# Normalised projection with residual, then integer-rounded gated feed-forward over 8192 tokens

A Trainium2 kernel in raw Bass, and a series of changes to it. Each change is traced through the code, then its result is given.

The kernel keeps 64 token tiles of 128 rows resident in `xs` and passes over them in three phases, each written as a body for a pair of 512-token groups and run by `pairs`: first pair, a `Fori` loop, last pair. Phase 1 normalises each tile on ScalarE, transposes and multiplies it on TensorE with the operand split into high and low halves, and adds the residual on VectorE, which also gathers the next group's statistics and the row sums and maxima of the new tile. Phase 2 rounds the normalised tiles to integers, forms the gated product and spills all of it but the last group's to `h_dram`; phase 3 reloads it, rounds it, multiplies by the down weights and adds the result back before the store. Order between engines, and between dependent instructions of one engine, comes from counting semaphores whose targets in the phases are mostly computed from tile, group or chunk numbers, while PSUM banks and small buffers alternate by parity.

## The inputs

The reference program's inputs, by name, type and shape:

~~~text
x: float32 [4, 2048, 512]
ctx_2048: float32 [4, 77, 1024]
mask_BxS2_if0: int32 [4, 77]
L0_xattn_W_in: float32 [512, 512]
L0_xattn_b_in: float32 [512]
L0_xattn_g_res: float32 [512]
L0_xattn_g_init: float32 [1024]
L0_ffn_clip_x: float32 [1]
L0_ffn_clip_down: float32 [1]
L0_ffn_w_gate: float32 [1408, 512]
L0_ffn_w_up: float32 [1408, 512]
L0_ffn_w_down: float32 [512, 1408]
~~~

## The kernel

This version passes the check below. Parts that the changes do not touch are left out, as marked.

~~~python
import math
from contextlib import ExitStack
import numpy as np
import concourse.bass as bass
from concourse import mybir
F32 = mybir.dt.float32
F16 = mybir.dt.float16
BF16 = mybir.dt.bfloat16
I32 = mybir.dt.int32
ALU = mybir.AluOpType
ACT = mybir.ActivationFunctionType
AX = mybir.AxisListType
P = 128
BATCH, SEQ, D = 4, 2048, 512
DG = 1024
NP = 77
INNER = 1408
TILES = BATCH * SEQ // P
GT = 4
GROUPS = TILES // GT
GTOK = GT * P
KC = D // P
IC = INNER // P
PAIRS = GROUPS // 2
PT = 2 * GT
PARTS = ((0, 4), (4, 8), (8, IC))
LN_EPS, RMS_EPS, EPSILON = 1e-5, 1e-5, 1e-3
QMAX = 127.0
MAGIC = 1.5 * 2.0 ** 23
X_UP = 2.0 ** 11
W_TOP = 256.0
HOT = 2.0 ** 15
TAB_TOP = X_UP * W_TOP / HOT
def at_least(eng, sem, value):
    if not isinstance(value, int) or value > 0:
        eng.wait_ge(sem, value)
def build(nc, x_in, ctx_in, lens_in, w_in, b_in, g_res, g_init, clip_x, clip_down, w_gate, w_up, w_down, out):
    x_v = x_in.rearrange("b s d -> (b s) d").rearrange("(g p j) d -> g p (j d)", g=GROUPS, p=P)
    out_v = out.rearrange("b s d -> (b s) d").rearrange("(g p j) d -> g p (j d)", g=GROUPS, p=P)
    h_dram = nc.dram_tensor("h_spill", [GROUPS, P, IC * GTOK], F32).ap()
    es = ExitStack()
    with es:
        def sb(name, shape, dt):
            return es.enter_context(nc.sbuf_tensor(name, shape, dt))
        def sem(name):
            return es.enter_context(nc.semaphore(name))
        xs = sb("xs", [P, TILES * D], F32)
        x2 = xs[:, :].rearrange("p (t d) -> p t d", d=D)
        wgu = sb("wgu", [P, 2 * KC * INNER], BF16)
# ... lines 50 to 56 left out
        def view(lo, n_bytes, dt):
            return work[:, lo // 4:(lo + n_bytes) // 4].bitcast(dt)
        whi = view(0, 4096, F16).rearrange("p (k e) -> p k e", k=KC)
        wlo = view(4096, 4096, F16).rearrange("p (k e) -> p k e", k=KC)
        hot = view(8192, 16384, F16)[0:NP, :].rearrange("q (g p j) -> q g p j", g=GROUPS, j=GT)
        hot_b = view(8192, 16384, F16)[0:NP, :].rearrange("q (b t) -> q b t", b=BATCH)
        tabhi = view(24576, 4096, F16)[0:NP, :].rearrange("q (b e) -> q b e", b=BATCH)
# ... lines 64 to 76 left out
        def scratch(lo, n_bytes, dt):
            return xs[:, lo // 4:(lo + n_bytes) // 4].bitcast(dt)
# ... lines 79 to 99 left out
        def small(name, n, dt=F32):
            return sb(name, [P, n], dt)
        nm2 = small("nm2", TILES)
        ssq = small("ssq", TILES)
        msq = small("msq", TILES)
        r2 = small("r2", TILES)
        bq = small("bq", TILES)
        t64 = view(32768, 256, F32)
        wmax = scratch(122624, 4 * (2 * IC + KC), F32)
# ... lines 109 to 119 left out
        nm = small("nm", 2 * GT)
        sum2 = small("sum2", PT)
        sc = small("sc", 24)
        gcol = small("gcol", KC)
# ... lines 124 to 128 left out
        NAMES = ("wtop", "wtop_all", "inv_m", "w_up", "tab_up", "down", "clipx", "clipd", "sigx", "sigd",
                 "xsq", "xsq_all", "xmax", "xscale", "xinv", "hmax", "hmax_all", "hscale", "hinv", "tmp", "tmp2")
        def s(name, n=1):
            k = NAMES.index(name)
            return sc[:, k:k + n]
        bank = [es.enter_context(nc.psum_tensor(f"bank{i}", [P, 512], F32)) for i in range(8)]
        psT, psO, psSq = bank[0:2], bank[2:4], bank[4:6]
        psG, psU, psX = bank[0:2], bank[2:4], bank[4:6]
        (par_in, ctx_loaded, win_loaded, consts_made, pool_step, dve_step, act_step, w_turned, w_taken, lens_ready,
         ends_done, ctx_squared, ctx_var, ctx_std, ctx_normed, dep_done, dep_taken, ge_ready, counted, hot_done,
         clips_exp, to_reduce, reduced, w_scaled, whi_done, tab_scaled, tabhi_done, wt_turned, wt_taken,
         inv_ready, shifted, nat_ready, sdrow_done, sdrow_taken, scratch_free) = [sem(n) for n in (
            "par_in ctx_loaded win_loaded consts_made pool_step dve_step act_step w_turned w_taken lens_ready "
            "ends_done ctx_squared ctx_var ctx_std ctx_normed dep_done dep_taken ge_ready counted hot_done "
            "clips_exp to_reduce reduced w_scaled whi_done tab_scaled tabhi_done wt_turned wt_taken "
            "inv_ready shifted nat_ready sdrow_done sdrow_taken scratch_free").split()]
        raw_loaded = [sem(f"raw_loaded{i}") for i in range(3)]
        x_loaded = [sem("x_loaded_even"), sem("x_loaded_odd")]
        (stats_done, aggr_done, var_ready, std_ready, rr_done, norm_ready, xn_done, turned, hi_done, lo_done,
         mm_done, x2_done, mean_done, sq_done, max_done) = [sem(n) for n in (
            "stats_done aggr_done var_ready std_ready rr_done norm_ready xn_done turned hi_done lo_done "
            "mm_done x2_done mean_done sq_done max_done").split()]
        (xvar_ready, xstd_done, xmax_ready, xroot_done, xscale_ready, v_done, rnd_done, xq_done, xq_turned,
# ... lines 152 to 160 left out
        class At:
            def __init__(self, i):
                self.i = i
                self.static = isinstance(i, int)
            def tile(self, off):
                return PT * self.i + off
            def group(self, off):
                return 2 * self.i + off
            def chunk(self, off):
                return 2 * IC * self.i + off
            def col(self, off):
                t = self.tile(off)
                return slice(t, t + 1) if self.static else bass.ds(t, 1)
            def batch(self, off):
                return self.tile(off) // (SEQ // P)
            def loads(self, n):
                return self.i + (n + 1) // 2
            def has(self, off, unit, total):
                return not self.static or 0 <= unit * self.i + off < total
        def pairs(eng, body):
            body(At(0))
            with eng.Fori(1, PAIRS - 1) as i:
                body(At(i))
            body(At(PAIRS - 1))
        @block.sync
        def _(sp):
# ... lines 187 to 203 left out
            def load_x(at):
                for h in range(2):
                    at_least(sp, x_loaded[h], 16 * at.i)
                    sp.dma_start(xs[:, bass.ds(at.group(h) * (GT * D), GT * D)],
                                 x_v[at.group(h), :, :]).then_inc(x_loaded[h], 16)
            load_x(At(0))
            with sp.Fori(1, PAIRS) as i:
                load_x(At(i))
            def store_h(at):
                for h in range(2):
                    if at.static and at.group(h) == GROUPS - 1:
                        continue
                    for p, (c0, c1) in enumerate(PARTS):
                        sp.wait_ge(h_done, at.chunk(IC * h + c1))
                        sp.dma_start(h_dram[at.group(h), :, c0 * GTOK:c1 * GTOK],
                                     h2[:, c0:c1, :].rearrange("p c n -> p (c n)")).then_inc(h_stored[p], 16)
            pairs(sp, store_h)
            def load_h(group, b):
                for p, (c0, c1) in enumerate(PARTS):
                    yield lambda p=p, c0=c0, c1=c1: sp.dma_start(
                        hin[b][:, c0:c1, :].rearrange("p c n -> p (c n)"),
                        h_dram[group, :, c0 * GTOK:c1 * GTOK]).then_inc(h_loaded[b][p], 16)
            for p in range(3):
                sp.wait_ge(h_stored[p], 16 * (GROUPS - 1))
            sp.wait_ge(up_done, GROUPS * IC)
            for go in load_h(0, 1):
                go()
            def step(at):
                for h in range(2):
                    if at.has(h + 2, 2, GROUPS):
                        for p, go in enumerate(load_h(at.group(h + 1), h)):
                            sp.wait_ge(hr_done, 3 * at.group(h) + p + 1)
                            go()
                    if at.has(h - 1, 2, GROUPS):
                        store_out(at, h - 1)
            def store_out(at, off):
                sp.wait_ge(y_added, 4 * at.group(off) + 4)
                group = GROUPS - 1 if at.static and at.group(off) == 0 else at.group(off - 1)
                sp.dma_start(out_v[group, :, :], xs[:, bass.ds(group * (GT * D), GT * D)]).then_inc(
                    stored[off % 2], 16)
            pairs(sp, step)
            store_out(At(PAIRS), -1)
            for h in range(2):
                sp.wait_ge(stored[h], 16 * PAIRS)
        @block.gpsimd
        def _(pool):
# ... lines 250 to 277 left out
            for n, (one, every) in enumerate((("wtop", "wtop_all"), ("xsq", "xsq_all"), ("hmax", "hmax_all"))):
                pool.wait_ge(to_reduce, n + 1)
                nc.gpsimd.partition_all_reduce(s(every), s(one), P, bass.bass_isa.ReduceOp.max).then_inc(reduced, 1)
            def add_y(at):
                for m in range(PT):
                    t = TILES - GT + m if at.static and at.group(m // GT) == 0 else at.tile(m - GT)
                    pool.wait_ge(y_scaled, at.tile(m + 1))
                    nc.gpsimd.tensor_tensor(x2[:, t, :], x2[:, t, :], ys[:, m % GT, :], ALU.add).then_inc(y_added, 1)
            pairs(pool, add_y)
        @block.tensor
        def _(pe):
# ... lines 289 to 329 left out
            def turn(at, off):
                pe.wait_ge(xn_done, at.tile(off + 1))
                at_least(pe, lo_done, at.tile(off - 1))
                for k in range(KC):
                    last = nc.tensor.transpose(psT[off % 2][:, k * P:(k + 1) * P],
                                               xn[:, off % 2, k * P:(k + 1) * P], id32[:, :])
                last.then_inc(turned, 1)
            def product(at, off):
                z = off % 2
                ps = psO[z][:, :]
                pe.wait_ge(hi_done, at.tile(off + 1))
                at_least(pe, x2_done, at.tile(off - 1))
# ... lines 342 to 348 left out
                pe.wait_ge(lo_done, at.tile(off + 1))
# ... lines 350 to 352 left out
            def phase1(at):
                for m in range(PT):
                    if at.has(m + 1, PT, TILES):
                        turn(at, m + 1)
                    product(at, m)
            turn(At(0), 0)
            pairs(pe, phase1)
            def turn_xq(at, goff, jj):
                pe.wait_ge(xq_done, 2 * at.group(goff) + jj + 1)
                at_least(pe, xqT_done, 2 * at.group(goff) + jj - 1)
                ps = psX[jj][:, :].bitcast(BF16).rearrange("p (j k n) -> p j k n", j=2, k=KC)
                for j in range(2):
                    for k in range(KC):
                        last = nc.tensor.transpose(ps[:, j, k, :], xq[:, 2 * jj + j, k * P:(k + 1) * P], id16[:, :])
                last.then_inc(xq_turned, 1)
            def phase2(at):
                for h in range(2):
                    pe.wait_ge(xqT_done, 2 * at.group(h) + 2)
                    for c in range(IC):
# ... lines 372 to 381 left out
                        last.then_inc(up_done, 1)
                        if c in (4, 7) and at.has(h + 1, 2, GROUPS):
                            turn_xq(at, h + 1, (4, 7).index(c))
            turn_xq(At(0), 0, 0)
            turn_xq(At(0), 0, 1)
            pairs(pe, phase2)
            for c in range(KC):
# ... lines 389 to 392 left out
            def phase3(at):
                for h in range(2):
                    if at.static and at.i == 0 and h == 1:
                        pe.wait_ge(sdrow_taken, 1)
                    at_least(pe, y_scaled, at.tile(GT * (h - 1)))
# ... lines 398 to 409 left out
        def _(act):
# ... lines 411 to 421 left out
            def shift(w):
                act.wait_ge(inv_ready, w + 1)
                raw, tiles = ((raw_g, IC), (raw_u, IC), (raw_d, KC))[w]
                rows = raw.rearrange("p (c d) -> p c d", c=tiles)
                for c in range(tiles):
                    k = w * IC + c
                    last = nc.scalar.activation(rows[:, c, :], rows[:, c, :], ACT.Identity, scale=winv[:, k:k + 1],
                                                bias=magic[:, 0:1])
                last.then_inc(shifted, 1)
            shift(0)
            act.wait_ge(w_scaled, 1)
            nc.scalar.copy(whi.rearrange("p k e -> p (k e)"), wp).then_inc(whi_done, 1)
            act.wait_ge(tab_scaled, 1)
            nc.scalar.copy(tabhi.rearrange("q b e -> q (b e)"), dep).then_inc(tabhi_done, 1)
            shift(1)
            shift(2)
            n = 0
            for w in range(3):
                for c0 in range(0, IC, 2):
                    act.wait_ge(wt_turned, n + 1)
                    m = min(2, IC - c0)
                    ps = bank[6 + n % 2][:, :].bitcast(BF16).rearrange("p (c k i) -> p c k i", c=2, k=KC)
                    if w < 2:
                        to = wguT[:, w, :, c0 * P:(c0 + m) * P].rearrange("p k (c i) -> p c k i", c=m)
                        nc.scalar.copy(to, ps[:, 0:m]).then_inc(wt_taken, 1)
                    else:
                        nc.scalar.copy(wdT[:, c0:c0 + m, :], ps[:, 0:m].rearrange("p c k i -> p c (k i)")
                                       ).then_inc(wt_taken, 1)
                    n += 1
            def normalise(at, off):
                if off % GT == 0:
                    act.wait_ge(norm_ready, at.group(off // GT) + 1)
                at_least(act, turned, at.tile(off - 1))
                z, g = off % 2, off // GT % 2
                c = GT * g + off % GT
                nc.scalar.activation(xn[:, z, :], x2[:, at.tile(off), :], ACT.Identity, scale=rr[:, c:c + 1],
                                     bias=nm[:, c:c + 1]).then_inc(xn_done, 1)
            def high(at, off):
                act.wait_ge(turned, at.tile(off + 1))
                at_least(act, mm_done, at.tile(off - 1))
                z = off % 2
                nc.scalar.copy(hiT[:, z].rearrange("p k n -> p (k n)"), psT[z][:, :]).then_inc(hi_done, 1)
            def squares2(at, off):
                act.wait_ge(mean_done, at.tile(off + 1))
                at_least(act, max_done, at.tile(off - 1))
                t = at.tile(off)
                nc.scalar.activation(psSq[off % 2][:, :], x2[:, t, :], ACT.Square, bias=nm2[:, at.col(off)],
                                     accum_out=ssq[:, at.col(off)]).then_inc(sq_done, 1)
            def root(at, goff):
                z = goff % 2
                act.wait_ge(var_ready, at.group(goff) + 1)
                nc.scalar.activation(vv[:, GT * z:GT * z + GT], vv[:, GT * z:GT * z + GT], ACT.Sqrt
                                     ).then_inc(std_ready, 1)
            def phase1(at):
                for m in range(PT):
                    if at.has(m + 1, PT, TILES):
                        high(at, m + 1)
                    if at.has(m + 2, PT, TILES):
                        normalise(at, m + 2)
                    if at.has(m - 2, PT, TILES):
                        squares2(at, m - 2)
                    if m % GT == 1 and at.has(m // GT + 1, 2, GROUPS):
                        root(at, m // GT + 1)
            root(At(0), 0)
            normalise(At(0), 0)
            normalise(At(0), 1)
            high(At(0), 0)
            pairs(act, phase1)
            squares2(At(PAIRS), -2)
            squares2(At(PAIRS), -1)
            act.wait_ge(xvar_ready, 1)
            nc.scalar.activation(r2[:, :], t64[:, :], ACT.Sqrt).then_inc(xstd_done, 1)
            act.wait_ge(xmax_ready, 1)
            nc.scalar.activation(s("xmax"), s("xsq_all"), ACT.Sqrt).then_inc(xroot_done, 1)
            act.wait_ge(xscale_ready, 1)
            def scale_x(at, goff, j):
                at_least(act, rnd_done, 2 * at.group(goff) + j // 2)
                off = GT * goff + j
                nc.scalar.activation(v2[:, j % 2, :], x2[:, at.tile(off), :], ACT.Identity, scale=r2[:, at.col(off)],
                                     bias=bq[:, at.col(off)]).then_inc(v_done, 1)
            def take_xqT(at, goff, jj):
                act.wait_ge(xq_turned, 2 * at.group(goff) + jj + 1)
                ps = psX[jj][:, :].bitcast(BF16).rearrange("p (j k n) -> p j k n", j=2, k=KC)
                to = xqT[:, goff % 2, :, 2 * jj * P:2 * (jj + 1) * P].rearrange("p k (j n) -> p j k n", j=2)
                nc.scalar.copy(to, ps).then_inc(xqT_done, 1)
            def phase2(at):
                for h in range(2):
                    for c in range(IC):
                        n = h * IC + c
                        act.wait_ge(gate_done, at.chunk(n + 1))
                        at_least(act, h_done, at.chunk(n - 1))
                        nc.scalar.activation(sil[:, n % 2, :], psG[n % 2][:, :], ACT.Silu, scale=sgu[:, c:c + 1]
                                             ).then_inc(silu_done, 1)
                        if at.has(h + 1, 2, GROUPS):
                            if c in (0, 1, 3, 4):
                                scale_x(at, h + 1, (0, 1, 3, 4).index(c))
                            if c in (6, 9):
                                take_xqT(at, h + 1, (6, 9).index(c))
            for j in range(GT):
                scale_x(At(0), 0, j)
            take_xqT(At(0), 0, 0)
            take_xqT(At(0), 0, 1)
            pairs(act, phase2)
            act.wait_ge(hscale_ready, 1)
            def scale_h(at, h):
                for p, (c0, c1) in enumerate(PARTS):
                    if h % 2 or not (at.static and at.group(h) == 0):
                        act.wait_ge(h_loaded[h % 2][p], 16 * at.loads(h))
                    part = hin[h % 2][:, c0:c1, :].rearrange("p c n -> p (c n)")
                    nc.scalar.activation(part, part, ACT.Identity, scale=s("hinv"), bias=magic[:, 0:1]
                                         ).then_inc(hs_done, 1)
            def phase3(at):
                for h in range(2):
                    if at.has(h + 1, 2, GROUPS):
                        scale_h(at, h + 1)
            scale_h(At(0), 0)
            pairs(act, phase3)
        @block.vector
        def _(dve):
            steps = [0]
            def link(ins):
                steps[0] += 1
                ins.then_inc(dve_step, 1)
                dve.wait_ge(dve_step, steps[0])
# ... lines 546 to 586 left out
            link(nc.vector.scalar_tensor_tensor(s("wtop")[0:NP, :], first[0:NP, BATCH:BATCH + 1], 1.0 / X_UP,
                                                s("wtop")[0:NP, :], ALU.mult, ALU.max))
            nc.vector.tensor_scalar(s("wtop"), s("wtop"), 1e-30, None, ALU.max).then_inc(to_reduce, 1)
            dve.wait_ge(clips_exp, 1)
            link(nc.vector.tensor_scalar(s("sigx", 2), s("sigx", 2), 1.0, None, ALU.add))
            link(nc.vector.reciprocal(s("sigx", 2), s("sigx", 2)))
            link(nc.vector.tensor_scalar(s("sigx", 2), s("sigx", 2), 1.0 / QMAX, None, ALU.mult))
            def row_scales(w):
                dve.wait_ge(raw_loaded[w], 16)
                raw, tiles = ((raw_g, IC), (raw_u, IC), (raw_d, KC))[w]
                cols = slice(w * IC, w * IC + tiles)
                link(nc.vector.tensor_reduce(wmax[:, cols], raw.rearrange("p (c d) -> p c d", c=tiles), AX.X, ALU.max,
                                             apply_absolute_value=True))
                link(nc.vector.tensor_scalar(wscale[:, cols], wmax[:, cols], 1.0 / QMAX, None, ALU.mult))
                nc.vector.reciprocal(winv[:, cols], wscale[:, cols]).then_inc(inv_ready, 1)
            def integers(w):
                raw, nat = ((raw_g, nat_g), (raw_u, nat_u), (raw_d, nat_d))[w]
                dve.wait_ge(shifted, w + 1)
                if w:
                    dve.wait_ge(nat_ready, w)
                nc.vector.tensor_scalar(nat, raw, MAGIC, QMAX, ALU.subtract, ALU.min).then_inc(nat_ready, 1)
            row_scales(0)
            dve.wait_ge(reduced, 1)
            link(nc.vector.reciprocal(s("inv_m"), s("wtop_all")))
            link(nc.vector.tensor_scalar(s("w_up"), s("inv_m"), W_TOP, None, ALU.mult))
            nc.vector.tensor_scalar(s("down"), s("wtop_all"), 1.0 / (X_UP * W_TOP), None, ALU.mult)
            link(nc.vector.tensor_scalar(s("tab_up"), s("inv_m"), TAB_TOP, None, ALU.mult))
            nc.vector.tensor_scalar(wp, wp, s("w_up"), None, ALU.mult).then_inc(w_scaled, 1)
            nc.vector.tensor_scalar(dep, dep, s("tab_up")[0:NP, :], None, ALU.mult).then_inc(tab_scaled, 1)
            row_scales(1)
            row_scales(2)
            for b in range(BATCH):
                if b:
                    dve.wait_ge(counted, b)
                nc.vector.tensor_scalar(ge, iota_t, pos[:, b:b + 1], first[0:NP, b:b + 1], ALU.is_ge, ALU.mult
                                        ).then_inc(ge_ready, 1)
                if b == 0:
                    integers(0)
                dve.wait_ge(counted, b + 1)
                for c in range(SEQ // 512):
                    last = nc.vector.tensor_scalar(hot_b[:, b, c * 512:(c + 1) * 512], bank[c][0:NP, :], 1.0,
                                                   pcol[0:NP, :], ALU.max, ALU.is_equal)
                last.then_inc(hot_done, 1)
                dve.wait_ge(hot_done, b + 1)
                nc.vector.tensor_scalar(hot_b[:, b, :], hot_b[:, b, :], HOT, None, ALU.mult)
            dve.wait_ge(whi_done, 1)
            nc.vector.tensor_tensor(wlo.rearrange("p k e -> p (k e)"), wp, whi.rearrange("p k e -> p (k e)"),
                                    ALU.subtract)
            dve.wait_ge(tabhi_done, 1)
            nc.vector.tensor_tensor(tablo.rearrange("q b e -> q (b e)"), dep, tabhi.rearrange("q b e -> q (b e)"),
                                    ALU.subtract)
            integers(1)
            integers(2)
            dve.wait_ge(nat_ready, 3)
            nc.vector.memset(s("tmp"), 0.0).then_inc(scratch_free, 1)
            def bn(at, off):
                if off % GT == 0:
                    dve.wait_ge(x_loaded[off // GT % 2], 16 * at.loads(off // GT + 1))
                nc.vector.bn_stats(stv[:, off // GT % 2, off % GT, :], x2[:, at.tile(off), :]).then_inc(stats_done, 1)
            def gather(at, goff):
                z = goff % 2
                for j in range(GT):
                    nc.vector.bn_aggr(mvv[:, z, j, :], stv[:, z, j, :]).then_inc(aggr_done, 1)
                dve.wait_ge(aggr_done, at.tile(GT * goff + GT))
                nc.vector.tensor_scalar(vv[:, GT * z:GT * z + GT], mvv[:, z, :, 1], (1.0 + RMS_EPS) / X_UP ** 2,
                                        LN_EPS * RMS_EPS / X_UP ** 2, ALU.mult, ALU.add).then_inc(var_ready, 1)
            def inverse(at, goff):
                z = goff % 2
                c = slice(GT * z, GT * z + GT)
                dve.wait_ge(std_ready, at.group(goff) + 1)
                nc.vector.reciprocal(rr[:, c], vv[:, c]).then_inc(rr_done, 1)
                dve.wait_ge(rr_done, at.group(goff) + 1)
                nc.vector.scalar_tensor_tensor(nm[:, c], mvv[:, z, :, 0], -1.0, rr[:, c], ALU.mult, ALU.mult
                                               ).then_inc(norm_ready, 1)
            def low_part(at, off):
                z = off % 2
                dve.wait_ge(hi_done, at.tile(off + 1))
                at_least(dve, mm_done, at.tile(off - 1))
                nc.vector.tensor_tensor(loT[:, z].rearrange("p k n -> p (k n)"), psT[z][:, :],
                                        hiT[:, z].rearrange("p k n -> p (k n)"), ALU.subtract).then_inc(lo_done, 1)
            def residual(at, off):
                dve.wait_ge(mm_done, at.tile(off + 1))
                t = at.tile(off)
                nc.vector.scalar_tensor_tensor(x2[:, t, :], psO[off % 2][:, :], s("down"), x2[:, t, :], ALU.mult,
                                               ALU.add, accum_out=sum2[:, off % PT:off % PT + 1]).then_inc(x2_done, 1)
            def mean(at, off):
                dve.wait_ge(x2_done, at.tile(off + 1))
                nc.vector.tensor_scalar(nm2[:, at.col(off)], sum2[:, off % PT:off % PT + 1], -1.0 / D, None, ALU.mult
                                        ).then_inc(mean_done, 1)
            def largest(at, off):
                dve.wait_ge(sq_done, at.tile(off + 1))
                nc.vector.tensor_reduce(msq[:, at.col(off)], psSq[off % 2][:, :], AX.X, ALU.max).then_inc(max_done, 1)
            def phase1(at):
                for m in range(PT):
                    j, goff = m % GT, m // GT + 1
                    if j == 2 and at.has(goff, 2, GROUPS):
                        inverse(at, goff)
                    if at.has(m + 1, PT, TILES):
                        low_part(at, m + 1)
                    if at.has(m - 1, PT, TILES):
                        residual(at, m - 1)
                    if j < 2 and at.has(goff, 2, GROUPS):
                        bn(at, GT * goff + 2 * j)
                    if at.has(m - 1, PT, TILES):
                        mean(at, m - 1)
                    if j < 2 and at.has(goff, 2, GROUPS):
                        bn(at, GT * goff + 2 * j + 1)
                    if j == 1 and at.has(goff, 2, GROUPS):
                        dve.wait_ge(stats_done, at.tile(GT * goff + GT))
                    if at.has(m - 3, PT, TILES):
                        largest(at, m - 3)
                    if j == 1 and at.has(goff, 2, GROUPS):
                        gather(at, goff)
            for j in range(GT):
                bn(At(0), j)
            dve.wait_ge(stats_done, GT)
            gather(At(0), 0)
            inverse(At(0), 0)
            low_part(At(0), 0)
            pairs(dve, phase1)
            end = At(PAIRS)
            residual(end, -1)
            mean(end, -1)
            largest(end, -3)
            largest(end, -2)
            largest(end, -1)
            dve.wait_ge(max_done, TILES)
            nc.vector.tensor_scalar(t64[:, :], ssq[:, :], 1.0 / D, LN_EPS, ALU.mult, ALU.add).then_inc(xvar_ready, 1)
            dve.wait_ge(xvar_ready, 1)
            link(nc.vector.reciprocal(bq[:, :], t64[:, :]))
            link(nc.vector.tensor_tensor(bq[:, :], bq[:, :], msq[:, :], ALU.mult))
            nc.vector.tensor_reduce(s("xsq"), bq[:, :], AX.X, ALU.max).then_inc(to_reduce, 1)
            def newton(root, square, tmp):
                link(nc.vector.reciprocal(tmp, root))
                link(nc.vector.tensor_tensor(tmp, tmp, square, ALU.mult))
                link(nc.vector.tensor_tensor(tmp, tmp, root, ALU.add))
                link(nc.vector.tensor_scalar(root, tmp, 0.5, None, ALU.mult))
            dve.wait_ge(xstd_done, 1)
            dve.wait_ge(to_reduce, 2)
            newton(r2[:, :], t64[:, :], bq[:, :])
            dve.wait_ge(reduced, 2)
            nc.vector.tensor_scalar(s("xsq_all"), s("xsq_all"), 1e-30, None, ALU.max).then_inc(xmax_ready, 1)
            link(nc.vector.reciprocal(bq[:, :], r2[:, :]))
            dve.wait_ge(xroot_done, 1)
            newton(s("xmax"), s("xsq_all"), s("tmp"))
            link(nc.vector.tensor_tensor(s("xscale"), s("xmax"), s("sigx"), ALU.mult))
            link(nc.vector.reciprocal(s("xinv"), s("xscale")))
            link(nc.vector.tensor_scalar(r2[:, :], bq[:, :], s("xinv"), None, ALU.mult))
            link(nc.vector.tensor_scalar(sgu[:, :], wscale[:, 0:2 * IC], s("xscale"), None, ALU.mult))
            nc.vector.tensor_tensor(bq[:, :], nm2[:, :], r2[:, :], ALU.mult).then_inc(xscale_ready, 1)
            def round_x(at, goff, jj):
                n = 2 * at.group(goff) + jj
                dve.wait_ge(v_done, 2 * n + 2)
                at_least(dve, xq_turned, n - 1)
                part = xq[:, 2 * jj:2 * jj + 2, :]
                nc.vector.tensor_scalar(part, v2, MAGIC, MAGIC, ALU.add, ALU.subtract).then_inc(rnd_done, 1)
                dve.wait_ge(rnd_done, n + 1)
                nc.vector.tensor_scalar(part, part, QMAX, -QMAX - 1.0, ALU.min, ALU.max).then_inc(xq_done, 1)
            def largest_h(at, n):
                dve.wait_ge(h_done, at.chunk(n + 1))
                nc.vector.tensor_reduce(hm[:, n:n + 1], h2[:, n % IC, :], AX.X, ALU.max, apply_absolute_value=True
                                        ).then_inc(hmax_done, 1)
            def phase2(at):
                for h in range(2):
                    for c in range(IC):
                        n = h * IC + c
                        for p, (c0, _) in enumerate(PARTS):
                            if c == c0:
                                at_least(dve, h_stored[p], 16 * at.group(h))
                        dve.wait_ge(silu_done, at.chunk(n + 1))
                        dve.wait_ge(up_done, at.chunk(n + 1))
                        nc.vector.scalar_tensor_tensor(h2[:, c, :], psU[n % 2][:, :], sgu[:, IC + c:IC + c + 1],
                                                       sil[:, n % 2, :], ALU.mult, ALU.mult).then_inc(h_done, 1)
                        if c in (2, 5) and at.has(h + 1, 2, GROUPS):
                            round_x(at, h + 1, (2, 5).index(c))
                        if n:
                            largest_h(at, n - 1)
                largest_h(at, 2 * IC - 1)
                dve.wait_ge(hmax_done, at.chunk(2 * IC))
                nc.vector.tensor_tensor(hrun[:, :], hrun[:, :], hm[:, :], ALU.max).then_inc(hrun_done, 1)
            round_x(At(0), 0, 0)
            round_x(At(0), 0, 1)
            pairs(dve, phase2)
            dve.wait_ge(hrun_done, PAIRS)
            nc.vector.tensor_reduce(s("hmax"), hrun[:, :], AX.X, ALU.max).then_inc(to_reduce, 1)
            dve.wait_ge(reduced, 3)
            link(nc.vector.tensor_tensor(s("hscale"), s("hmax_all"), s("sigd"), ALU.mult))
            nc.vector.reciprocal(s("hinv"), s("hscale")).then_inc(hscale_ready, 1)
            dve.wait_ge(sdrow_done, 1)
            nc.vector.tensor_copy(sdrow, bank[4][:, :]).then_inc(sdrow_taken, 1)
            def round_h(at, h):
                for p, (c0, c1) in enumerate(PARTS):
                    n = 3 * at.group(h) + p
                    dve.wait_ge(hs_done, n + 1)
                    if p < 2:
                        at_least(dve, part_used, 2 * at.group(h - 1) + p + 1)
                    else:
                        at_least(dve, y_summed, at.tile(GT * h))
# ... lines 785 to 789 left out
            def scale_y(at, off):
                for j in range(GT):
                    dve.wait_ge(y_summed, at.tile(GT * off + j + 1))
                    at_least(dve, y_added, at.tile(GT * (off - 1) + j + 1))
                    nc.vector.scalar_tensor_tensor(ys[:, j, :], bank[4 * (off % 2) + j][:, :], s("hscale"),
                                                   sdrow, ALU.mult, ALU.mult).then_inc(y_scaled, 1)
            def phase3(at):
                for h in range(2):
                    if at.has(h - 1, 2, GROUPS):
                        scale_y(at, h - 1)
                    if at.has(h + 1, 2, GROUPS):
                        round_h(at, h + 1)
            round_h(At(0), 0)
            pairs(dve, phase3)
            scale_y(At(PAIRS), -1)
INPUTS = ("x", "ctx_2048", "mask_BxS2_if0", "L0_xattn_W_in", "L0_xattn_b_in", "L0_xattn_g_res", "L0_xattn_g_init",
          "L0_ffn_clip_x", "L0_ffn_clip_down", "L0_ffn_w_gate", "L0_ffn_w_up", "L0_ffn_w_down")
def kernel(**inputs):
# ... lines 808 to 813 left out
    for name in INPUTS:
        a = np.ascontiguousarray(inputs[name])
        arrays[name] = a
        args.append(nc.dram_tensor(name, a.shape, mybir.dt.from_np(a.dtype), kind="ExternalInput").ap())
    out = nc.dram_tensor("out", (BATCH, SEQ, D), mybir.dt.float32, kind="ExternalOutput").ap()
# ... lines 819 to 822 left out
~~~

## The check

Each version is built for the chip and then run in the instruction-level simulator with its race detector on. The run must end, and the outputs must be finite and agree with the reference within bounds. A version can fail by a data race (a PSUM bank conflict among them), a semaphore race, a deadlock, NaN or inf, wrong values, a read of memory that it has not written, or a refusal by the build. The simulator fills memory that was never written with NaN and refuses most reads of bytes that still belong to an earlier tile.

## Change 1, to the kernel above

~~~diff
--- before.py
+++ after.py
@@ -478,8 +478,8 @@
                         high(at, m + 1)
                     if at.has(m + 2, PT, TILES):
                         normalise(at, m + 2)
-                    if at.has(m - 2, PT, TILES):
-                        squares2(at, m - 2)
+                    if at.has(m - 1, PT, TILES):
+                        squares2(at, m - 1)
                     if m % GT == 1 and at.has(m // GT + 1, 2, GROUPS):
                         root(at, m // GT + 1)
             root(At(0), 0)
@@ -487,7 +487,6 @@
             normalise(At(0), 1)
             high(At(0), 0)
             pairs(act, phase1)
-            squares2(At(PAIRS), -2)
             squares2(At(PAIRS), -1)
             act.wait_ge(xvar_ready, 1)
             nc.scalar.activation(r2[:, :], t64[:, :], ACT.Sqrt).then_inc(xstd_done, 1)
@@ -645,6 +644,7 @@
                 nc.vector.bn_stats(stv[:, off // GT % 2, off % GT, :], x2[:, at.tile(off), :]).then_inc(stats_done, 1)
             def gather(at, goff):
                 z = goff % 2
+                dve.wait_ge(stats_done, at.tile(GT * goff + GT))
                 for j in range(GT):
                     nc.vector.bn_aggr(mvv[:, z, j, :], stv[:, z, j, :]).then_inc(aggr_done, 1)
                 dve.wait_ge(aggr_done, at.tile(GT * goff + GT))
@@ -685,16 +685,15 @@
                         low_part(at, m + 1)
                     if at.has(m - 1, PT, TILES):
                         residual(at, m - 1)
+                    if at.has(m - 2, PT, TILES):
+                        largest(at, m - 2)
                     if j < 2 and at.has(goff, 2, GROUPS):
                         bn(at, GT * goff + 2 * j)
-                    if at.has(m - 1, PT, TILES):
-                        mean(at, m - 1)
-                    if j < 2 and at.has(goff, 2, GROUPS):
                         bn(at, GT * goff + 2 * j + 1)
                     if j == 1 and at.has(goff, 2, GROUPS):
                         dve.wait_ge(stats_done, at.tile(GT * goff + GT))
-                    if at.has(m - 3, PT, TILES):
-                        largest(at, m - 3)
+                    if at.has(m - 1, PT, TILES):
+                        mean(at, m - 1)
                     if j == 1 and at.has(goff, 2, GROUPS):
                         gather(at, goff)
             for j in range(GT):
@@ -707,7 +706,6 @@
             end = At(PAIRS)
             residual(end, -1)
             mean(end, -1)
-            largest(end, -3)
             largest(end, -2)
             largest(end, -1)
             dve.wait_ge(max_done, TILES)
~~~

The change moves `squares2` and `largest` one tile earlier in `phase1`, places `mean` after both `bn` calls, trims the tail calls and adds a `stats_done` wait in `gather`. Two things are to be checked: whether each `psSq` bank is read by `largest` before `squares2` refills it, and whether the `mean_done`, `sq_done` and `max_done` waits always find their producers issued earlier.

`psSq` is `bank[4:6]` indexed by `off % 2`, so tiles t and t - 2 share a bank. `squares2` on tile t waits `at_least(act, max_done, at.tile(off - 1))`, a count of t - 1. In `phase1`, `largest(at, m - 2)` covers tiles 0 to 61 (56 + 7 - 2 in the last pair), and the tail adds 62 and 63: 64 increments, one per tile, in order. The Trainium skill's PSUM page gives VectorE a strict FIFO queue, so count t - 1 includes the finished read of tile t - 2, and the bank is free.

Scalar step `m` runs `squares2` on tile `m - 1`. It needs `mean` of that tile, from vector step `m`, and `largest` of tile `m - 3`, from vector step `m - 1`. Before that `mean`, vector step `m` awaits `hi_done` for tile `m + 1`, which `high` raises ahead of `squares2` in scalar step `m`, and `sq_done` for tile `m - 2`, which scalar step `m - 1` supplies without needing this step's `mean`. In the tails, `mean(end, -1)` brings `mean_done` to 64 before `largest(end, -2)`. The wait in `gather` repeats its callers' count. Every wait is fed from behind, and the last count, `TILES`, is reached exactly.

Verdict: it passes the check.

Result: the version passed the check.

## Change 2, on top of change 1

~~~diff
--- before.py
+++ after.py
@@ -644,7 +644,6 @@
                 nc.vector.bn_stats(stv[:, off // GT % 2, off % GT, :], x2[:, at.tile(off), :]).then_inc(stats_done, 1)
             def gather(at, goff):
                 z = goff % 2
-                dve.wait_ge(stats_done, at.tile(GT * goff + GT))
                 for j in range(GT):
                     nc.vector.bn_aggr(mvv[:, z, j, :], stv[:, z, j, :]).then_inc(aggr_done, 1)
                 dve.wait_ge(aggr_done, at.tile(GT * goff + GT))
@@ -720,7 +719,6 @@
                 link(nc.vector.tensor_tensor(tmp, tmp, root, ALU.add))
                 link(nc.vector.tensor_scalar(root, tmp, 0.5, None, ALU.mult))
             dve.wait_ge(xstd_done, 1)
-            dve.wait_ge(to_reduce, 2)
             newton(r2[:, :], t64[:, :], bq[:, :])
             dve.wait_ge(reduced, 2)
             nc.vector.tensor_scalar(s("xsq_all"), s("xsq_all"), 1e-30, None, ALU.max).then_inc(xmax_ready, 1)
~~~

The change deletes the `stats_done` wait inside `gather` and the `to_reduce` wait ahead of the `newton` call on `r2`. Two things are to be checked: whether every `gather` call still follows a wait covering the `stv` entries it reads, and whether the reduction into `s("xsq")` is ordered before the first write of `bq` in `newton`.

`gather` is called twice in the text. The prologue call follows `dve.wait_ge(stats_done, GT)`, behind four `bn` calls; the `phase1` call follows `dve.wait_ge(stats_done, at.tile(GT * goff + GT))` under the same condition, `j == 1 and at.has(goff, 2, GROUPS)`. Both counts cover every `bn_stats` issued so far, so the `stv` reads stay ordered.

The reduction `nc.vector.tensor_reduce(s("xsq"), bq[:, :], AX.X, ALU.max)` is not wrapped in `link`; its completion shows only in `to_reduce`, as the second increment. The next vector wait is `xstd_done`. Its producer, the `ACT.Sqrt` into `r2`, waits for `xvar_ready` alone, which was raised before `bq` was even filled. So `xstd_done` can stand at 1 while the reduction still reads `bq`.

`newton` then receives `bq` as `tmp`, and `link(nc.vector.reciprocal(tmp, root))` writes it; the `dve_step` wait inside `link` comes after that write, and the `reduced` wait comes after all of `newton`. The Trainium skill's VectorE page says the DRAIN between instructions is no data-visibility fence. The write of `bq` races with the reduction's read.

Verdict: it fails with a data race.

Result: the version failed with a data race.

~~~text
RaceCondition: Single-core race (core 0)
WRITE(bq) without proper synchronization with prior op READ(bq) which is DVE instruction #515, but this WRITE is only synchronized with DVE instructions through #514.
Prior Instruction I-4243 : DVE TensorReduce wait:S[dve_step]>=30 out=[dt.float32@sc_set+10:[[24, 128], [1, 1]]] in=[dt.float32@bq_set:[[64, 128], [1, 64]]] op=AluOpType.max axis=AxisListType.X  update:S[to_reduce]++1
Current Instruction I-4245 : DVE Reciprocal wait:S[xstd_done]>=1 out=[dt.float32@bq_set:[[64, 128], [1, 64]]] in=[dt.float32@r2_set:[[64, 128], [1, 64]]]  update:S[dve_step]++1
~~~

## Change 3, to the kernel above

~~~diff
--- before.py
+++ after.py
@@ -685,16 +685,15 @@
                         low_part(at, m + 1)
                     if at.has(m - 1, PT, TILES):
                         residual(at, m - 1)
+                    if at.has(m - 2, PT, TILES):
+                        largest(at, m - 2)
                     if j < 2 and at.has(goff, 2, GROUPS):
                         bn(at, GT * goff + 2 * j)
-                    if at.has(m - 1, PT, TILES):
-                        mean(at, m - 1)
-                    if j < 2 and at.has(goff, 2, GROUPS):
                         bn(at, GT * goff + 2 * j + 1)
                     if j == 1 and at.has(goff, 2, GROUPS):
                         dve.wait_ge(stats_done, at.tile(GT * goff + GT))
-                    if at.has(m - 3, PT, TILES):
-                        largest(at, m - 3)
+                    if at.has(m - 1, PT, TILES):
+                        mean(at, m - 1)
                     if j == 1 and at.has(goff, 2, GROUPS):
                         gather(at, goff)
             for j in range(GT):
~~~

The change has the vector engine's `phase1` call `largest` on tile `m - 2` right after `residual`, and call `mean` after both `bn` calls, leaving the tail and scalar engine as they were. Two things are to be checked: whether each `largest` in `phase1` waits on a `sq_done` that can arrive, and whether `largest(end, -3)` reads a `psSq` bank still holding its tile.

Vector step `m` now awaits `sq_done` for tile `m - 2`. Scalar step `m` still runs `squares2(at, m - 2)`, which needs `mean` of that tile, from vector step `m - 1`, and `largest` of tile `m - 4`, from vector step `m - 2`. Ahead of it, `normalise` can need `norm_ready`, which `inverse` raises at the head of vector step `m`. Every `sq_done` in `phase1` therefore arrives.

With `m` = 7 in the last pair, `largest(at, m - 2)` reaches tile 56 + 5 = 61, so `phase1` alone brings `max_done` to 62. The tail still calls `largest(end, -3)`, tile 61 again, a second read of `psSq[1]`, which is `bank[5]`. The scalar tail's `squares2(At(PAIRS), -1)` writes the same bank; it waits for `max_done` 62, already reached, and `mean_done` 64, raised by `mean(end, -1)` just before that second read.

Nothing then orders the scalar write after the vector read. The Trainium skill's PSUM page makes two engines in one bank and quadrant a collision, reads included, so a chip is at risk as well.

Verdict: it fails with a data race.

Result: the version failed with a data race.

~~~text
PsumBankConflict: PSUM bank conflict (core 0): Activation WRITE(bank5) and the earlier DVE READ(bank5) both use PSUM bank 5, partitions 0-31, and nothing orders them: the earlier instruction is DVE instruction #510 and engine Activation is only synchronized with DVE instructions through #509. Two engines may not access one 2048-byte PSUM bank within the same 32-partition quadrant at the same time, reads included and whether or not their bytes overlap (here partitions 0-127 on DVE and 0-127 on Activation): the bank is one single-ported RAM per partition and the hardware does not arbitrate. On trn2 the NEFF runs to completion and NRT reports TRAINIUM_NC_ERROR_TYPE_PSUM_COLLISION (NRT_EXEC_COMPLETED_WITH_ERR, code 1004), a colliding read can return corrupted data and a colliding Activation or DVE write is mostly dropped; measured for every pairing of a PE write, an Activation read or write and a DVE read or write in one block, clean across quadrants and across banks. Order the two with a semaphore wait, or put them on different banks. (neuron-cc's scheduler fences such pairs, in a pass concourse does not run; Tile serializes the accesses to each PSUM bank.)
[cut]
~~~
